# A change to a kernel

A Trainium2 kernel in Tile for eight cores. Each change is traced through the code before it is run; then its result is given, and at the end why.

## The inputs

From the reference program:

~~~python
kernel_name = 'mk_seq_preln_d2_jaxref_r4_888953'
~~~

The reference program's inputs, by name, type and shape, before any split over the cores:

~~~text
L0_attn_x: bfloat16 [8, 512, 256]
L0_attn_wq: bfloat16 [64, 256]
L0_attn_wk: bfloat16 [64, 256]
L0_attn_wv: bfloat16 [64, 256]
L0_attn_wo: bfloat16 [256, 64]
L0_ffn_gate_w: bfloat16 [8, 256]
L0_ffn_wg: bfloat16 [8, 256, 352]
L0_ffn_wu: bfloat16 [8, 256, 352]
L0_ffn_wd: bfloat16 [8, 352, 256]
L0_ffn_swg: bfloat16 [256, 704]
L0_ffn_swu: bfloat16 [256, 704]
L0_ffn_swd: bfloat16 [704, 256]
L1_attn_Wq: bfloat16 [256, 256]
L1_attn_bq: bfloat16 [256]
L1_attn_Wk: bfloat16 [256, 256]
L1_attn_bk: bfloat16 [256]
L1_attn_Wv: bfloat16 [256, 256]
L1_attn_bv: bfloat16 [256]
L1_attn_Wp: bfloat16 [256, 256]
L1_attn_bp: bfloat16 [256]
L1_ffn_W1: bfloat16 [8, 256, 1024]
L1_ffn_W2: bfloat16 [8, 1024, 256]
L1_ffn_Wg: bfloat16 [256, 8]
L1_ffn_bg: bfloat16 [8]
~~~

## The kernel

This version passes the check below. Parts that the changes do not touch are left out, as marked.

~~~python
import math
from contextlib import ExitStack
import concourse.bass as bass
import concourse.tile as tile
from concourse import mybir
BF = mybir.dt.bfloat16
F32 = mybir.dt.float32
I16 = mybir.dt.int16
ACT = mybir.ActivationFunctionType
ALU = mybir.AluOpType
AX = mybir.AxisListType
# ... lines 12 to 17 stand in the diff
def kernel(tc, ins, outs):
    with ExitStack() as stack:
        _body(tc, ins, outs, stack)
def _body(tc, ins, outs, stack):
    nc = tc.nc
    out = outs[0]
    V, S, G, T = nc.vector, nc.scalar, nc.gpsimd, nc.tensor
    H = (0, 1)
    const = stack.enter_context(tc.sbuf_pool(name="const", bufs=1))
    wts = stack.enter_context(tc.sbuf_pool(name="wts", bufs=1))
    work = stack.enter_context(tc.sbuf_pool(name="work", bufs=1))
    ps = stack.enter_context(tc.psum_pool(name="ps", bufs=2))
    psg = stack.enter_context(tc.psum_pool(name="psg", bufs=4))
    psa = stack.enter_context(tc.psum_pool(name="psa", bufs=2))
    stack.enter_context(tc.manual_schedule(engines={mybir.EngineType.PE}))
    def mm(shape, dt=F32, name="mm"):
        return ps.tile(shape, dt, name=name, tag="mm", padded_shape=None)
    def big(shape, dt=F32, name="gu"):
# ... lines 36 to 42 stand in the diff
    onesb = const.tile([P, P], BF, name="onesb")
    ident = const.tile([P, P], BF, name="ident")
    ones256 = const.tile([P, P], BF, name="ones256")
    identf = const.tile([P, P], F32, name="identf")
    warm = const.tile([P, 1], F32, name="warm")
    V.memset(onesb[:], 1.0)
    G.affine_select(out=ident[:], in_=onesb[:], pattern=[[-1, P]], compare_op=ALU.is_equal, fill=0.0, base=0, channel_multiplier=1)
    V.memset(warm[:], 0.0)
    S.activation(out=warm[:], in_=warm[:], func=ACT.Exp)
# ... lines 52 to 54 left out
    onesf = const.tile([P, 1], F32, name="onesf")
# ... lines 56 to 60 left out
    wkv = const.tile([P, 256], BF, name="wkv")
    wqq = const.tile([P, 256], BF, name="wqq")
# ... lines 63 to 66 left out
    wo = const.tile([P, 2, 64], BF, name="wo")
# ... lines 68 to 77 left out
    wg = wts.tile([P, 8, 2, 352], BF, name="wg")
    wu = wts.tile([P, 8, 2, 352], BF, name="wu")
    wd = wts.tile([P, 8, 3, 256], BF, name="wd")
    for e in range(0, 8, 2):
        nc.sync.dma_start(out=wg[:, e:e + 2], in_=ins["L0_ffn_wg"][e:e + 2].rearrange("e (k p) i -> p e k i", p=P))
        nc.sync.dma_start(out=wu[:, e:e + 2], in_=ins["L0_ffn_wu"][e:e + 2].rearrange("e (k p) i -> p e k i", p=P))
        nc.sync.dma_start(out=wd[32:128, e:e + 2, 2], in_=ins["L0_ffn_wd"][e:e + 2, 256:352, :].rearrange("e p d -> p e d"))
# ... lines 85 to 93 stand in the diff
                nc.sync.dma_start(out=b[32 * h:32 * h + 16, :], in_=ins["L1_attn_" + n].rearrange("(g h d) -> h d g", h=4, d=16)[h])
    bvb = const.tile([P, 256], BF, name="bvb")
    bpb = const.tile([P, 256], BF, name="bpb")
    bgb = const.tile([P, 8], BF, name="bgb")
    nc.sync.dma_start(out=bvb[:], in_=ins["L1_attn_bv"][None, :].to_broadcast([P, 256]))
# ... lines 99 to 102 left out
    W1 = wts.tile([P, 8, 2, 1024], BF, name="W1")
# ... lines 104 to 108 left out
    mprev = const.tile([P, P], BF, name="mprev")
    mnext = const.tile([P, P], BF, name="mnext")
    iot = const.tile([P, P], BF, name="iot")
    wqp = const.tile([P, 2, 16, 32], BF, name="wqp")
    wkp = const.tile([P, 2, 16, 32], BF, name="wkp")
# ... lines 114 to 120 stand in the diff
        G.iota(iot[:], pattern=[[1, P]], base=0, channel_multiplier=0, allow_small_or_imprecise_dtypes=True)
        G.memset(swd[0:64, 5, :], 0.0)
        G.memset(wd[0:32, :, 2, :], 0.0)
        G.affine_select(out=mprev[:], in_=onesb[:], pattern=[[1, P]], compare_op=ALU.is_ge, fill=0.0, base=0, channel_multiplier=-1)
        G.affine_select(out=mnext[:], in_=onesb[:], pattern=[[-1, P]], compare_op=ALU.is_ge, fill=0.0, base=0, channel_multiplier=1)
# ... lines 126 to 129 left out
    def rstd_of(var, nm):
        ve = work.tile([P, 2], F32, name="ve" + nm)
        rs = work.tile([P, 2], F32, name="rs" + nm)
        V.tensor_scalar(out=ve[:], in0=var, scalar1=1e-5, scalar2=None, op0=ALU.add)
        G.tensor_tensor(out=rs[:], in0=ve[:], in1=mhalf[:], op=ALU.pow)
        return ve, rs
    def stats(xt, nm):
        st = work.tile([P, 2, 6], F32, name="st" + nm)
        mv = work.tile([P, 2, 2], F32, name="mv" + nm)
        for t in range(2):
            V.bn_stats(out=st[:, t], in_=xt[:, t])
        for t in range(2):
            V.bn_aggr(out=mv[:, t], in_=st[:, t])
        return mv
    x1 = [work.tile([P, 2, 256], F32, name="x1_%d" % h, tag="xa%d" % h) for h in H]
    gTc = const.tile([P, 2, 8], F32, name="gTc")
# ... lines 146 to 157 stand in the diff
            for t in range(2):
                for k in range(2):
# ... lines 160 to 165 stand in the diff
            V.reciprocal(out=r2[:], in_=ve[:])
            V.tensor_scalar(out=nmu[:], in0=mv[:, :, 0], scalar1=-1.0, scalar2=None, op0=ALU.mult)
            r20.append(r2)
            nm0.append(nmu)
            rs0.append(rs)
        psw = big([P, P], F32, "psw")
        for k in range(2):
            T.matmul(psw[:], onesb[:], wT[:, 0, k], start=(k == 0), stop=(k == 1))
        sw = ph0.tile([P, P], F32, name="sw")
# ... lines 175 to 233 stand in the diff
        pg = mm([P, 8], F32, "pgm")
        for k in range(2):
            T.matmul(pg[:], ones256[:], g[:, k], start=(k == 0), stop=(k == 1))
        V.tensor_tensor(out=gc[:], in0=g[:], in1=pg[:, None, :].to_broadcast([P, 2, 8]), op=ALU.subtract)
    gT = const.tile([P, 2, 8], BF, name="gT")
    def gate_weights():
        pgw = mm([P, 2, 8], BF, "pgw")
        for k in range(2):
            T.transpose(pgw[:, k], gw[:, k * P:(k + 1) * P], ident[0:8, 0:8])
        V.tensor_copy(out=gT[:], in_=pgw[:])
# ... lines 244 to 256 stand in the diff
                T.matmul(pl[:, t], xf[:, k, t * P:(t + 1) * P], gc[:, k], start=(k == 0), stop=(k == 1))
        return pl
    def transposed(s, nm, tag, eng):
        pt = mm([P, 2, 256], BF, "pt" + nm)
        sT = work.tile([P, 2, 256], BF, name="sT" + nm, tag=tag)
        for t in range(2):
            for k in range(2):
                T.transpose(pt[:, k, t * P:(t + 1) * P], s[:, t, k * P:(k + 1) * P], ident[:])
        if eng is S:
            S.copy(out=sT[:], in_=pt[:])
# ... lines 267 to 293 stand in the diff
        for t in range(2):
# ... lines 295 to 314 stand in the diff
        exs = work.tile([P, 2, 8], F32, name="exs" + nm)
        zs = work.tile([P, 2], F32, name="zs" + nm)
        s2 = work.tile([P, 2], F32, name="s2" + nm)
        for t in range(2):
            S.activation(out=ex[:, t], in_=lg[:, t], func=ACT.Exp, scale=rs[:, t:t + 1], bias=nb[:, t:t + 1], accum_out=zs[:, t:t + 1])
        for t in range(2):
            V.scalar_tensor_tensor(out=exs[:, t], in0=ex[:, t], scalar=1.0, in1=selb[:, t], op0=ALU.mult, op1=ALU.mult, accum_out=s2[:, t:t + 1])
        V.scalar_tensor_tensor(out=s2[:], in0=zs[:], scalar=1e-20, in1=s2[:], op0=ALU.mult, op1=ALU.add)
        V.reciprocal(out=s2[:], in_=s2[:])
        w20[h] = work.tile([P, 2, 8, 2], BF, name="w2" + nm)
        G.tensor_tensor(out=exs[:], in0=exs[:], in1=s2[:, :, None].to_broadcast([P, 2, 8]), op=ALU.mult)
        G.tensor_copy(out=w20[h][:, :, :, 0], in_=exs[:])
        G.tensor_tensor(out=w20[h][:, :, :, 1], in0=exs[:], in1=w20[h][:, :, :, 0], op=ALU.subtract)
# ... lines 328 to 333 left out
        V.tensor_reduce(out=wsl[h][:], in_=pw[:], axis=AX.X, op=ALU.add)
    def gather_part(xg, g, xh, cap, per, c):
        n = per * cap
        for k in range(2):
            pg = mm([P, n], F32, "pga")
            for t in range(2):
                T.matmul(pg[:], xh[:, t, k * P:(k + 1) * P], g[:, t, c * per:(c + 1) * per, :].rearrange("p a b -> p (a b)"), start=(t == 0), stop=(t == 1))
            if k == 0:
                V.tensor_copy(out=xg[:, k, c * n:(c + 1) * n], in_=pg[:])
            else:
                S.copy(out=xg[:, k, c * n:(c + 1) * n], in_=pg[:])
    def glu(pg, pu, shape, out, nm):
        th = hp.tile([P] + shape, BF, name="th" + nm, tag="th", bufs=3)
        t1 = hp.tile([P] + shape, BF, name="t1" + nm, tag="t1", bufs=3)
        S.activation(out=th[:], in_=pg, func=ACT.Tanh, scale=0.5)
        V.scalar_tensor_tensor(out=t1[:], in0=th[:], scalar=1.0, in1=pg, op0=ALU.add, op1=ALU.mult)
        V.scalar_tensor_tensor(out=out, in0=t1[:], scalar=0.5, in1=pu, op0=ALU.mult, op1=ALU.mult)
    shT = [None, None]
    def shared_up(h, m):
        if m == 0:
            shT[h] = work.tile([P, 6, 256], BF, name="shT%d" % h, tag="shT")
        c0 = min(m * P, 576)
        p = big([P, 2, 256], F32, "sgu")
# ... lines 357 to 363 stand in the diff
            po0[h] = acc([P, 2, 256], F32, "po0")
        for t in range(2):
            T.matmul(po0[h][:, t], shT[h][:, m, t * P:(t + 1) * P], swd[:, m], start=(m == 0 and t == 0), stop=False, skip_group_check=True)
    def l0_gather(h, c):
        if c == 0:
            xg0[h] = work.tile([P, 2, 8 * C0], BF, name="xg0%d" % h, tag="xg%d" % h)
        gather_part(xg0[h], g0[h], xh1[h], C0, 4, c)
    def l0_flip(h, q):
        if q == 0:
            st0[h] = work.tile([C0, 8, 256], BF, name="st0%d" % h, tag="st%d" % h)
        pt = mm([C0, 4, 256], BF, "pst")
        for e in range(4):
            for t in range(2):
                T.transpose(pt[:, e, t * P:(t + 1) * P], g0[h][:, t, 4 * q + e, :], ident[:])
        if q == 0:
            S.copy(out=st0[h][:, 4 * q:4 * q + 4], in_=pt[:])
        else:
            V.tensor_copy(out=st0[h][:, 4 * q:4 * q + 4], in_=pt[:])
    def l0_experts(h, fill):
        hTs, ys = {}, {}
# ... lines 384 to 391 left out
            hTs[e] = hp.tile([P, 3, C0], BF, name="hT", tag="hT", bufs=3)
# ... lines 393 to 411 left out
        V.tensor_tensor(out=x2[h][:], in0=po0[h][:], in1=x1[h][:], op=ALU.add)
    bqf = const.tile([P, 4], F32, name="bqf")
    bkf = const.tile([P, 4], F32, name="bkf")
    def attn_weights(n):
# ... lines 416 to 421 left out
        else:
            S.activation(out=(wqp if n == "Wq" else wkp)[:, :, :, 0:16], in_=pt[:].rearrange("p k (h d) -> p k h d", d=16),
                         func=ACT.Copy, scale=1.0 / 16 if n == "Wq" else 1.0)
            G.tensor_scalar(out=(bqf if n == "Wq" else bkf)[:], in0=(bqs if n == "Wq" else bks)[:], scalar1=1.0 / 16 if n == "Wq" else 1.0, scalar2=None, op0=ALU.mult)
    qT = [work.tile([P, 4, 256], BF, name="qT%d" % h) for h in H]
    kT = [work.tile([P, 4, 256], BF, name="kT%d" % h) for h in H]
    xT2 = [None, None]
    def norm2(h):
        mv = stats(x2[h], "2%d" % h)
        _, rs = rstd_of(mv[:, :, 1], "2%d" % h)
        xh = work.tile([P, 2, 256], BF, name="xh2%d" % h, tag="xh%d" % h)
        for t in range(2):
            normed(x2[h], mv, rs, xh, None, t)
        xT2[h] = transposed(xh, "2%d" % h, "xT%d" % h, S)
# ... lines 436 to 442 stand in the diff
        V.tensor_scalar(out=qT[h][:, g], in0=p[:, 0], scalar1=bqf[:, g:g + 1], scalar2=None, op0=ALU.add)
        S.activation(out=kT[h][:, g], in_=p[:, 1], func=ACT.Identity, bias=bkf[:, g:g + 1], scale=1.0)
    def vv(h):
        pv = mm([P, 2, 256], F32, "pv")
# ... lines 447 to 451 left out
    pTs = {}
    exps = []
    def scores(i, j, u):
        pS = [big([P, 4, P], F32, "pS%d" % s) for s in range(2)]
        for g in range(4):
            for s in range(2):
# ... lines 458 to 467 stand in the diff
    oo = {}
    def attend_pv(i):
        js = [j for j in (i - 1, i, i + 1) if 0 <= j < 4]
        po = acc([P, 16, 17], F32, "poa")
        first = True
        for j in js:
            for s in range(4):
                for g in range(4):
                    hd = 4 * g + s
                    T.matmul(po[:, hd], pTs[i, j, s][:, g], vaug[j // 2][:, j % 2, hd, :], start=first, stop=(j == js[-1]), skip_group_check=True)
                    first = False
        rsum = hp.tile([P, 16], F32, name="rsum")
        V.tensor_copy(out=sums[:, i], in_=po[:, :, 16])
        V.reciprocal(out=rsum[:], in_=sums[:, i])
        o = hp.tile([P, 16, 16], BF, name="o")
        V.tensor_tensor(out=o[:], in0=po[:, :, 0:16], in1=rsum[:, :, None].to_broadcast([P, 16, 16]), op=ALU.mult)
        oo[i] = o
    def attend_proj(i):
        pt = mm([P, 2, P], BF, "pto")
        for k in range(2):
            T.transpose(pt[:, k], oo[i][:, 8 * k:8 * k + 8, :].rearrange("p a b -> p (a b)"), ident[:])
        oT = hp.tile([P, 2, P], BF, name="oT")
        V.tensor_copy(out=oT[:], in_=pt[:])
        pp = mm([P, 256], F32, "pproj")
# ... lines 492 to 503 stand in the diff
        mx = work.tile([P, 2], F32, name="mx" + nm)
        V.tensor_reduce(out=mx[:], in_=lg[:], axis=AX.X, op=ALU.max)
        selb = work.tile([P, 2, 8], BF, name="selb" + nm)
        V.tensor_tensor(out=selb[:], in0=lg[:], in1=mx[:, :, None].to_broadcast([P, 2, 8]), op=ALU.is_ge)
        sel1[h] = selb
        xh3[h] = work.tile([P, 2, 256], BF, name="xh" + nm, tag="xh%d" % h)
# ... lines 510 to 529 stand in the diff
            for e in (2 * pr, 2 * pr + 1):
# ... lines 531 to 538 stand in the diff
        def down(pr):
            py = mm([P, 256], F32, "py1")
            for m in range(8):
                for i, e in enumerate((2 * pr, 2 * pr + 1)):
                    T.matmul(py[64 * i:64 * i + 64], hTs[e][:, m], W2[:, e, m], start=(m == 0), stop=(m == 7))
            y = hp.tile([P, 256], BF, name="y1%d" % h, tag="y", bufs=3)
            V.tensor_copy(out=y[:], in_=py[:])
            ys[pr] = y
        def scatter(pr):
# ... lines 548 to 554 stand in the diff
        for pr in range(4):
            down(pr)
            if pr + 2 < 4:
# ... lines 558 to 577 stand in the diff
            nc.sync.dma_start(out=x3[h][:], in_=x1d[h][:, :, :])
# ... lines 579 to 585 stand in the diff
            zs = work.tile([P, 2, 3], F32, name="zs" + nm)
            V.tensor_copy(out=lg[:], in_=pl[:])
            for t in range(2):
                V.max(out=m8[:, t], in_=lg[:, t])
            V.scalar_tensor_tensor(out=zs[:, :, 2], in0=m8[:, :, 0], scalar=-1.0, in1=rs[:], op0=ALU.mult, op1=ALU.mult)
            for t in range(2):
                S.activation(out=ex[:, t], in_=lg[:, t], func=ACT.Exp, scale=rs[:, t:t + 1], bias=zs[:, t, 2:3], accum_out=zs[:, t, 0:1])
            for t in range(2):
                V.scalar_tensor_tensor(out=ex[:, t], in0=lg[:, t], scalar=m8[:, t, 1:2], in1=ex[:, t], op0=ALU.is_ge, op1=ALU.mult, accum_out=zs[:, t, 1:2])
                V.scalar_tensor_tensor(out=zs[:, t, 0:1], in0=zs[:, t, 0:1], scalar=1e-20, in1=zs[:, t, 1:2], op0=ALU.mult, op1=ALU.add)
                V.reciprocal(out=zs[:, t, 0:1], in_=zs[:, t, 0:1])
                V.tensor_scalar(out=ex[:, t], in0=ex[:, t], scalar1=zs[:, t, 0:1], scalar2=None, op0=ALU.mult)
            xh = work.tile([P, 2, 256], BF, name="xh" + nm, tag="xh%d" % h)
            for t in range(2):
                normed(xt, mv, rs, xh, None, t)
            xT1[h] = transposed(xh, nm, "xT%d" % h, S)
            for m in range(6):
                shared_up(h, m)
            for m in range(6):
                shared_down(h, m)
            V.tensor_tensor(out=x2[h][:], in0=po0[h][:], in1=xt[:], op=ALU.add)
            for e in range(8):
                for m in range(3):
# ... lines 609 to 613 left out
                    glu(p[:, 0], p[:, 1], [256], shT[h][:, m], "s")
                for t in range(2):
                    py = mm([P, 256], F32, "py")
                    for m in range(3):
                        T.matmul(py[:], shT[h][:, m, t * P:(t + 1) * P], wd[:, e, m], start=(m == 0), stop=(m == 2))
                    V.scalar_tensor_tensor(out=x2[h][:, t], in0=py[:], scalar=ex[:, t, e:e + 1], in1=x2[h][:, t], op0=ALU.mult, op1=ALU.add)
        for h in H:
            norm2(h)
            for g in range(4):
                qk(h, g)
            vv(h)
        for i in range(4):
            js = [j for j in (i - 1, i, i + 1) if 0 <= j < 4]
            n = len(js) * P
# ... lines 628 to 638 stand in the diff
                    for a, j in enumerate(js):
                        c = slice(a * P, (a + 1) * P)
                        if j == i:
                            V.tensor_copy(out=sc[:, c], in_=pS[:, c])
# ... lines 643 to 651 left out
                    for a, j in enumerate(js):
                        V.tensor_copy(out=pTs[i, j, s][:, g], in_=pt[:, a])
            attend_pv(i)
            attend_proj(i)
        for h in H:
# ... lines 657 to 663 stand in the diff
                V.scalar_tensor_tensor(out=lg[:, t], in0=pl[:, t], scalar=rs[:, t:t + 1], in1=bgb[:], op0=ALU.mult, op1=ALU.add)
            V.tensor_reduce(out=mx[:], in_=lg[:], axis=AX.X, op=ALU.max)
            V.tensor_tensor(out=lg[:], in0=lg[:], in1=mx[:, :, None].to_broadcast([P, 2, 8]), op=ALU.is_ge)
            xh = work.tile([P, 2, 256], BF, name="xh" + nm, tag="xh%d" % h)
            for t in range(2):
                normed(x3[h], mv, rs, xh, None, t)
            xT = transposed(xh, nm, "xT%d" % h, S)
            hT = work.tile([P, 8, 256], BF, name="hT" + nm, tag="st0")
            for e in range(8):
                for m in range(8):
                    ph = big([P, 256], F32, "phf")
                    for k in range(2):
                        T.matmul(ph[:], W1[:, e, k, m * P:(m + 1) * P], xT[:, k], start=(k == 0), stop=(k == 1))
                    S.activation(out=hT[:, m], in_=ph[:], func=ACT.Gelu_apprx_tanh)
                for t in range(2):
                    py = mm([P, 256], F32, "pyf")
# ... lines 680 to 687 stand in the diff
                f[0](*f[1:])
        return run
    x1d = [nc.dram_tensor("x1d%d" % h, [P, 2, 256], F32) for h in H]
# ... lines 691 to 714 stand in the diff
    fa[1].append((l0_gather, 1, 0))
    fa[2].append((l0_gather, 1, 1))
    fa[3].append((l0_flip, 1, 0))
    fa[4].append((l0_flip, 1, 1))
# ... lines 719 to 724 stand in the diff
    fb = {0: [(norm2, 0)],
          1: [(qk, 0, 0), (qk, 0, 1)],
          2: [(qk, 0, 2), (qk, 0, 3)],
          3: [(vv, 0), (scores, 0, 0, 0)],
# ... lines 729 to 733 left out
    norm2(1)
    for g in range(4):
        qk(1, g)
    vv(1)
# ... lines 738 to 767 stand in the diff
            cc.remote_dma_broadcast_einops(every[h], mine[h][:], remote_sem=recv, repeat="R p f -> S p R f")
            cc.wait_inc(recv, 16, acquire=[every[h]])
        for r in range(8):
            nc.sync.dma_start(out=out[r, 256 * h:256 * h + 256].rearrange("(t p) e -> p t e", p=P), in_=every[h][:, r].rearrange("p (t e) -> p t e", t=2))
~~~

## The check

Each version is built for the chip and then run in the instruction-level simulator with its race detector on. The run must end, and the outputs must be finite and agree with the reference within bounds. A version can fail by a data race, a semaphore race, a deadlock, NaN or inf, wrong values, a read of memory that it has not written, or a refusal by the build. The simulator fills memory that was never written with NaN and refuses most reads of bytes that still belong to an earlier tile. Tile gives a tile its slot at its first write; tiles of one tag take their slots in the order in which the code first writes them, while other ready work may be reordered; a deadlock over slots is found when the kernel is built.

## Change 1, to the kernel above

~~~diff
--- before.py
+++ after.py
@@ -12,6 +12,7 @@
 ALL = ("core_a", "core_b", "hbm")
 P = 128
 C0 = 112
+HARD = 4096.0
 C1 = 64
 def input_shard_spec():
     return {"L0_attn_x": (ALL, None, None)}
@@ -36,7 +37,7 @@
         return psg.tile(shape, dt, name=name, tag="gu")
     def acc(shape, dt=F32, name="acc"):
         return psa.tile(shape, dt, name=name, tag="acc")
-    x = [work.tile([P, 2, 256], BF, name="x%d" % h) for h in H]
+    x = [work.tile([P, 2, 256], BF, name="x%d" % h, tag="x%d" % h) for h in H]
     xr = ins["L0_attn_x"][0].rearrange("(t p) e -> p t e", p=P)
     for h in H:
         nc.sync.dma_start(out=x[h][:], in_=xr[:, 2 * h:2 * h + 2])
@@ -85,9 +86,10 @@
         for e1 in (e, e + 1):
             nc.sync.dma_start(out=wd[:, e1, 0:2], in_=ins["L0_ffn_wd"][e1, 0:256, :].rearrange("(k p) d -> p k d", p=P))
     wa = {}
-    for n in ("Wq", "Wk", "Wv", "Wp"):
-        wa[n] = const.tile([P, 2, 256], BF, name="a_" + n)
-        nc.sync.dma_start(out=wa[n][:], in_=ins["L1_attn_" + n].rearrange("(k p) e -> p k e", p=P))
+    every0 = const.tile([P, 8, 512], BF, name="every0")
+    for i, n in enumerate(("Wq", "Wk", "Wv", "Wp")):
+        wa[n] = every0[:, i, :].rearrange("p (k e) -> p k e", k=2)
+        nc.sync.dma_start(out=wa[n], in_=ins["L1_attn_" + n].rearrange("(k p) e -> p k e", p=P))
     with nc.allow_non_contiguous_dma(reason="256 bias values into strips"):
         for h in range(4):
             for b, n in ((bqs, "bq"), (bks, "bk")):
@@ -114,7 +116,7 @@
     wvT = const.tile([P, 2, 256], BF, name="wvT")
     wpT = const.tile([P, 2, 256], BF, name="wpT")
     vaug = [work.tile([P, 2, 16, 17], BF, name="vaug%d" % h) for h in H]
-    vio = const.tile([P, 4, 2, 8], F32, name="vio")
+    vio = const.tile([P, 6, 2, 8], F32, name="vio")
     def late_constants():
         V.tensor_copy(out=identf[:], in_=ident[:])
         G.affine_select(out=ltri[:], in_=onesb[:], pattern=[[1, P]], compare_op=ALU.is_gt, fill=0.0, base=0, channel_multiplier=-1)
@@ -146,12 +148,12 @@
     Wgc = const.tile([P, 2, 8], F32, name="Wgc")
     with tc.sbuf_pool(name="ph0", bufs=1, reuse_waits="tile") as ph0:
         wT = ph0.tile([P, 2, 2, P], BF, name="wT")
+        xT = [ph0.tile([P, 2, 256], BF, name="xT%d" % h) for h in H]
         ptr = [mm([P, 2, P], BF, "ptr") for _ in range(2)]
-        for i, w in enumerate((wkv, wqq)):
+        def flip_w(i, w):
             for k in range(2):
                 T.transpose(ptr[i][:, k], w[:, k * P:(k + 1) * P], ident[:])
             S.copy(out=wT[:, i], in_=ptr[i][:])
-        xT = [ph0.tile([P, 2, 256], BF, name="xT%d" % h) for h in H]
         nm0, r20, rs0 = [], [], []
         for h in H:
             pxT = big([P, 2, 256], BF, "pxT")
@@ -160,6 +162,8 @@
                     T.transpose(pxT[:, k, t * P:(t + 1) * P], x[h][:, t, k * P:(k + 1) * P], ident[:])
             mv = stats(x[h], "0%d" % h)
             S.copy(out=xT[h][:], in_=pxT[:])
+            if h == 0:
+                flip_w(0, wkv)
             ve, rs = rstd_of(mv[:, :, 1], "0%d" % h)
             r2 = work.tile([P, 2], F32, name="r2%d" % h)
             nmu = work.tile([P, 2], F32, name="nmu%d" % h)
@@ -175,59 +179,61 @@
         S.copy(out=sw[:], in_=psw[:])
         kvf = ph0.tile([P, 4, P], F32, name="kvf")
         vf = ph0.tile([P, 4, 64], F32, name="vf")
-        for h in H:
-            for t in range(2):
-                pkv = mm([P, P], F32, "pkv")
-                for k in range(2):
-                    T.matmul(pkv[:], xT[h][:, k, t * P:(t + 1) * P], wT[:, 0, k], start=(k == 0), stop=(k == 1))
-                i = 2 * h + t
-                V.scalar_tensor_tensor(out=kvf[:, i], in0=sw[:], scalar=nm0[h][:, t:t + 1], in1=pkv[:], op0=ALU.mult, op1=ALU.add)
-                S.activation(out=vf[:, i], in_=kvf[:, i, 64:128], func=ACT.Copy, scale=r20[h][:, t:t + 1])
-        pwo = big([64, 2, P], BF, "pwo")
-        for k in range(2):
-            T.transpose(pwo[:, k], wo[:, k], ident[:])
-        woT = ph0.tile([64, 256], F32, name="woT")
-        S.copy(out=woT[:], in_=pwo[:].rearrange("p a b -> p (a b)"))
-        pe = acc([64, 64], F32, "pe")
-        for i in range(4):
-            T.matmul(pe[:], vf[:, i], kvf[:, i, 0:64], start=(i == 0), stop=(i == 3))
-        mb = big([P, P], F32, "mb")
-        for k in range(2):
-            T.matmul(mb[:], ones256[:], wT[:, 1, k], start=(k == 0), stop=(k == 1))
-        eT = ph0.tile([64, 2, 64], F32, name="eT")
-        V.tensor_scalar(out=eT[:], in0=pe[:, None, :].to_broadcast([64, 2, 64]), scalar1=math.sqrt(3.0 / 64), scalar2=None, op0=ALU.mult)
         wc = ph0.tile([P, 2, P], F32, name="wc")
         wch = ph0.tile([P, 2, P], BF, name="wch")
         wcl = ph0.tile([P, 2, P], BF, name="wcl")
-        V.tensor_tensor(out=wc[:], in0=wT[:, 1], in1=mb[:, None, :].to_broadcast([P, 2, P]), op=ALU.subtract)
-        S.copy(out=wch[:], in_=wc[:])
-        G.tensor_tensor(out=wcl[:], in0=wc[:], in1=wch[:], op=ALU.subtract)
-        pm = acc([P, 256], F32, "pm")
-        T.matmul(pm[:], eT[:].rearrange("p a b -> p (a b)"), woT[:], start=True, stop=True)
-        qc = ph0.tile([P, 512], BF, name="qc")
-        qt = ph0.tile([P, 512], BF, name="qt")
-        pq = big([P, 512], F32, "pq")
-        n = 0
-        for w in (wch, wcl):
-            for k in range(2):
-                for h in H:
-                    T.matmul(pq[:, 256 * h:256 * h + 256], w[:, k], xT[h][:, k], start=(n == 0), stop=(n >= 6), skip_group_check=True)
+        pwo = big([64, 2, P], BF, "pwo")
+        woT = ph0.tile([64, 256], F32, name="woT")
+        for h in H:
+            pkv = acc([P, 2, P], F32, "pkv")
+            for t in range(2):
+                for k in range(2):
+                    T.matmul(pkv[:, t], xT[h][:, k, t * P:(t + 1) * P], wT[:, 0, k], start=(k == 0), stop=(k == 1))
+            for t in range(2):
+                i = 2 * h + t
+                V.scalar_tensor_tensor(out=kvf[:, i], in0=sw[:], scalar=nm0[h][:, t:t + 1], in1=pkv[:, t], op0=ALU.mult, op1=ALU.add)
+                S.activation(out=vf[:, i], in_=kvf[:, i, 64:128], func=ACT.Copy, scale=r20[h][:, t:t + 1])
+            if h == 0:
+                flip_w(1, wqq)
+                mb = mm([P, P], F32, "mb")
+                for k in range(2):
+                    T.matmul(mb[:], ones256[:], wT[:, 1, k], start=(k == 0), stop=(k == 1))
+                V.tensor_tensor(out=wc[:], in0=wT[:, 1], in1=mb[:, None, :].to_broadcast([P, 2, P]), op=ALU.subtract)
+                V.tensor_copy(out=wch[:], in_=wc[:])
+                G.tensor_tensor(out=wcl[:], in0=wc[:], in1=wch[:], op=ALU.subtract)
+        for k in range(2):
+            T.transpose(pwo[:, k], wo[:, k], ident[:])
+        S.copy(out=woT[:], in_=pwo[:].rearrange("p a b -> p (a b)"))
+        pe = mm([64, 64], F32, "pe")
+        for i in range(4):
+            T.matmul(pe[:], vf[:, i], kvf[:, i, 0:64], start=(i == 0), stop=(i == 3))
+        eT = ph0.tile([64, 2, 64], F32, name="eT")
+        V.tensor_scalar(out=eT[:], in0=pe[:, None, :].to_broadcast([64, 2, 64]), scalar1=math.sqrt(3.0 / 64), scalar2=None, op0=ALU.mult)
+        qc = [ph0.tile([P, 256], BF, name="qc%d" % h) for h in H]
+        qt = [ph0.tile([P, 256], BF, name="qt%d" % h) for h in H]
+        pq = [big([P, 256], F32, "pq") for h in H]
+        for h in H:
+            n = 0
+            for w in (wch, wcl):
+                for k in range(2):
+                    T.matmul(pq[h][:], w[:, k], xT[h][:, k], start=(n == 0), stop=(n == 3))
                     n += 1
-        S.copy(out=qt[64:128, :], in_=pq[64:128, :])
-        S.copy(out=qc[0:64, :], in_=pq[0:64, :])
+            S.copy(out=qt[h][64:128, :], in_=pq[h][64:128, :])
+            S.copy(out=qc[h][0:64, :], in_=pq[h][0:64, :])
+            V.tensor_tensor(out=qc[h][64:128, :], in0=pq[h][64:128, :], in1=qt[h][64:128, :], op=ALU.subtract)
         mh = ph0.tile([P, 256], BF, name="mh")
         ml = ph0.tile([P, 256], BF, name="ml")
         G.memset(ml[64:128, :], 0.0)
+        pm = mm([P, 256], F32, "pm")
+        T.matmul(pm[:], eT[:].rearrange("p a b -> p (a b)"), woT[:], start=True, stop=True)
         V.tensor_copy(out=mh[:], in_=pm[:])
         V.tensor_tensor(out=ml[0:64, :], in0=pm[0:64, :], in1=mh[0:64, :], op=ALU.subtract)
-        V.tensor_tensor(out=qc[64:128, :], in0=pq[64:128, :], in1=qt[64:128, :], op=ALU.subtract)
         late_constants()
         for h in H:
             for t in range(2):
-                po = mm([P, 256], F32, "po")
-                c = (2 * h + t) * P
-                T.matmul(po[:], qc[:, c:c + P], mh[:], start=True, stop=False)
-                T.matmul(po[:], qc[:, c:c + P], ml[:], start=False, stop=True)
+                po = big([P, 256], F32, "po")
+                T.matmul(po[:], qc[h][:, t * P:(t + 1) * P], mh[:], start=True, stop=False)
+                T.matmul(po[:], qc[h][:, t * P:(t + 1) * P], ml[:], start=False, stop=True)
                 V.scalar_tensor_tensor(out=x1[h][:, t], in0=po[:], scalar=rs0[h][:, t:t + 1], in1=x[h][:, t], op0=ALU.mult, op1=ALU.add)
     hp = stack.enter_context(tc.sbuf_pool(name="hp", bufs=2, reuse_waits="tile"))
     def centred(g, gc):
@@ -244,13 +250,17 @@
         centred(gT, gTc)
     def normed(xt, mv, rs, nm, tag, t):
         V.tensor_scalar(out=nm[:, t], in0=xt[:, t], scalar1=mv[:, t, 0:1], scalar2=rs[:, t:t + 1], op0=ALU.subtract, op1=ALU.mult)
-    def raw_logits(xt, gc, nm):
+    xfs = {}
+    def flipped(xt, nm):
         pt = big([P, 2, 256], F32, "pt" + nm)
         for t in range(2):
             for k in range(2):
                 T.transpose(pt[:, k, t * P:(t + 1) * P], xt[:, t, k * P:(k + 1) * P], identf[:])
         xf = hp.tile([P, 2, 256], F32, name="xf" + nm, tag="xf", bufs=1)
         S.copy(out=xf[:], in_=pt[:])
+        xfs[nm] = xf
+    def raw_logits(gc, nm):
+        xf = xfs[nm]
         pl = mm([P, 2, 8], F32, "pl" + nm)
         for t in range(2):
             for k in range(2):
@@ -267,27 +277,30 @@
         else:
             V.tensor_copy(out=sT[:], in_=pt[:])
         return sT
-    def places(selb, cap, nm, vcol):
+    def places(selb, cap, nm, checks):
         pp = mm([P, 2, 8], F32, "pp" + nm)
         T.matmul(pp[:], ltri[:], selb[:], start=True, stop=False, skip_group_check=True)
         T.matmul(pp[:, 1], onesb[:], selb[:, 0], start=False, stop=True, skip_group_check=True)
         posm = work.tile([P, 2, 8], F32, name="posm" + nm)
+        pos = work.tile([P, 2, 8], BF, name="pos" + nm)
         V.scalar_tensor_tensor(out=posm[:], in0=selb[:], scalar=-1000.0, in1=pp[:], op0=ALU.mult, op1=ALU.add)
-        ov = work.tile([P, 2, 8], F32, name="ov" + nm)
-        G.tensor_scalar(out=ov[:], in0=posm[:], scalar1=float(cap - 1000), scalar2=None, op0=ALU.is_ge)
-        G.tensor_tensor(out=vio[:, vcol], in0=ov[:], in1=selb[:], op=ALU.mult)
-        return posm
-    def one_hot(posm, cap, nm, tag):
-        g = work.tile([P, 2, 8, cap], BF, name="g" + nm, tag=tag)
-        for t in range(2):
-            for e in range(8):
-                V.tensor_scalar(out=g[:, t, e, :], in0=iot[:, 0:cap], scalar1=posm[:, t, e:e + 1], scalar2=1000.0, op0=ALU.subtract, op1=ALU.is_equal)
+        V.tensor_scalar(out=pos[:], in0=posm[:], scalar1=1000.0, scalar2=None, op0=ALU.add)
+        for col, c in checks:
+            ov = work.tile([P, 2, 8], F32, name="ov%s%d" % (nm, col))
+            G.tensor_scalar(out=ov[:], in0=posm[:], scalar1=float(c - 1000), scalar2=1.0 if c == C1 else HARD, op0=ALU.is_ge, op1=ALU.mult)
+            G.tensor_tensor(out=vio[:, col], in0=ov[:], in1=selb[:], op=ALU.mult)
+        return pos
+    def one_hot(pos, cap, nm, tag, g=None):
+        if g is None:
+            g = work.tile([P, 2, 8, cap], BF, name="g" + nm, tag=tag)
+        for t in range(2):
+            V.tensor_tensor(out=g[:, t], in0=iot[:, None, 0:cap].to_broadcast([P, 8, cap]), in1=pos[:, t, :, None].to_broadcast([P, 8, cap]), op=ALU.is_equal)
         return g
     x2 = [work.tile([P, 2, 256], F32, name="x2_%d" % h) for h in H]
     xh1, xT1, wsl, g0, st0, xg0, w20, sel0 = ([None, None] for _ in range(8))
     def l0_logits(h):
         nm = "1%d" % h
-        pl = raw_logits(x1[h], gTc, nm)
+        pl = raw_logits(gTc, nm)
         lg = work.tile([P, 2, 8], F32, name="lg" + nm)
         V.tensor_copy(out=lg[:], in_=pl[:])
         m8 = work.tile([P, 2, 8], F32, name="m8" + nm)
@@ -295,20 +308,29 @@
             V.max(out=m8[:, t], in_=lg[:, t])
         selb = work.tile([P, 2, 8], BF, name="selb" + nm)
         V.tensor_tensor(out=selb[:], in0=lg[:], in1=m8[:, :, 1:2].to_broadcast([P, 2, 8]), op=ALU.is_ge)
+        sel0[h] = (lg, m8, selb)
+    mr0 = [None, None]
+    def l0_stats(h):
+        nm = "1%d" % h
+        flipped(x1[h], nm)
         mv = stats(x1[h], nm)
         _, rs = rstd_of(mv[:, :, 1], nm)
+        mr0[h] = mv, rs
         xh1[h] = work.tile([P, 2, 256], BF, name="xh" + nm, tag="xh%d" % h)
-        sel0[h] = (lg, m8, selb, mv, rs)
     def l0_norm(h):
-        lg, m8, selb, mv, rs = sel0[h]
+        mv, rs = mr0[h]
         for t in range(2):
             normed(x1[h], mv, rs, xh1[h], None, t)
         xT1[h] = transposed(xh1[h], "h1%d" % h, "xT%d" % h, S)
     def l0_places(h):
         nm = "1%d" % h
-        lg, m8, selb, mv, rs = sel0[h]
-        posm = places(selb, C0, nm, h)
-        g0[h] = one_hot(posm, C0, nm, "g%d" % h)
+        lg, m8, selb = sel0[h]
+        pos = places(selb, C0, nm, [(h, C0)])
+        g0[h] = one_hot(pos, C0, nm, "g%d" % h)
+    def l0_weights(h):
+        nm = "1%d" % h
+        lg, m8, selb = sel0[h]
+        rs = mr0[h][1]
         nb = work.tile([P, 2], F32, name="nb" + nm)
         V.scalar_tensor_tensor(out=nb[:], in0=m8[:, :, 0], scalar=-1.0, in1=rs[:], op0=ALU.mult, op1=ALU.mult)
         ex = work.tile([P, 2, 8], F32, name="ex" + nm)
@@ -357,7 +379,13 @@
         for i, w in enumerate((swg, swu)):
             for k in range(2):
                 T.matmul(p[:, i], w[:, k, c0:c0 + P], xT1[h][:, k], start=(k == 0), stop=(k == 1))
-        glu(p[:, 0], p[:, 1], [256], shT[h][:, m], "s")
+        th = hp.tile([P, 256], BF, name="ths", tag="th", bufs=3)
+        t1 = hp.tile([P, 256], BF, name="t1s", tag="t1", bufs=3)
+        u = hp.tile([P, 256], BF, name="us", tag="oT")
+        S.activation(out=th[:], in_=p[:, 0], func=ACT.Tanh, scale=0.5)
+        S.activation(out=u[:], in_=p[:, 1], func=ACT.Copy, scale=0.5)
+        V.scalar_tensor_tensor(out=t1[:], in0=th[:], scalar=1.0, in1=p[:, 0], op0=ALU.add, op1=ALU.mult)
+        G.tensor_tensor(out=shT[h][:, m], in0=t1[:], in1=u[:], op=ALU.mult)
     po0 = [None, None]
     def shared_down(h, m):
         if m == 0:
@@ -436,7 +464,7 @@
         for t in range(2):
             G.tensor_tensor(out=x2[h][:, t], in0=x2[h][:, t], in1=bpb[:], op=ALU.add)
     def qk(h, g):
-        p = mm([P, 2, 256], F32, "pqk")
+        p = (mm if h == 0 else big)([P, 2, 256], F32, "pqk")
         for i, w in enumerate((wqp, wkp)):
             for k in range(2):
                 T.matmul(p[:, i], w[:, k, 4 * g:4 * g + 4, :].rearrange("p a b -> p (a b)"), xT2[h][:, k], start=(k == 0), stop=(k == 1))
@@ -458,10 +486,10 @@
                 r = slice(32 * (2 * u + s), 32 * (2 * u + s) + 32)
                 T.matmul(pS[s][:, g], kT[j // 2][r, g, (j % 2) * P:(j % 2 + 1) * P], qT[i // 2][r, g, (i % 2) * P:(i % 2 + 1) * P], start=True, stop=True)
         for s in range(2):
-            pT = hp.tile([P, 4, P], BF, name="pT", tag="pT", bufs=16)
+            pT = hp.tile([P, 4, P], BF, name="pT", tag="pT", bufs=15)
             exps.append(S.activation(out=pT[:], in_=pS[s][:], func=ACT.Exp))
             if i != j:
-                V.tensor_tensor(out=pT[:], in0=pT[:], in1=(mprev if j == i + 1 else mnext)[:, None, :].to_broadcast([P, 4, P]), op=ALU.mult)
+                (G if (i, j) in ((1, 0), (2, 1)) else V).tensor_tensor(out=pT[:], in0=pT[:], in1=(mprev if j == i + 1 else mnext)[:, None, :].to_broadcast([P, 4, P]), op=ALU.mult)
             pTs[i, j, 2 * u + s] = pT
     sums = work.tile([P, 4, 16], F32, name="sums")
     x3 = [work.tile([P, 2, 256], F32, name="x3_%d" % h, tag="xa%d" % h) for h in H]
@@ -492,12 +520,18 @@
         for k in range(2):
             T.matmul(pp[:], oT[:, k], wpT[:, k], start=(k == 0), stop=(k == 1))
         V.tensor_tensor(out=x3[i // 2][:, i % 2], in0=pp[:], in1=x2[i // 2][:, i % 2], op=ALU.add)
-    xh3, g1, xg1, st1, sel1 = ([None, None] for _ in range(5))
+    xh3, g1, xg1, st1, sel1, pos1 = ([None, None] for _ in range(6))
+    mr1 = [None, None]
+    def l1_stats(h):
+        nm = "3%d" % h
+        flipped(x3[h], nm)
+        mv = stats(x3[h], nm)
+        _, rs = rstd_of(mv[:, :, 1], nm)
+        mr1[h] = mv, rs
     def l1_logits(h):
         nm = "3%d" % h
-        mv = stats(x3[h], nm)
-        _, rs = rstd_of(mv[:, :, 1], nm)
-        pl = raw_logits(x3[h], Wgc, nm)
+        mv, rs = mr1[h]
+        pl = raw_logits(Wgc, nm)
         lg = work.tile([P, 2, 8], F32, name="lg" + nm)
         for t in range(2):
             V.scalar_tensor_tensor(out=lg[:, t], in0=pl[:, t], scalar=rs[:, t:t + 1], in1=bgb[:], op0=ALU.mult, op1=ALU.add)
@@ -510,20 +544,20 @@
         for t in range(2):
             normed(x3[h], mv, rs, xh3[h], None, t)
     def l1_places(h):
-        posm = places(sel1[h], C1, "3%d" % h, 2 + h)
-        g1[h] = one_hot(posm, C1, "3%d" % h, "g%d" % h)
+        pos1[h] = places(sel1[h], C1, "3%d" % h, [(2 + h, C1), (4 + h, 2 * C1)])
+        g1[h] = one_hot(pos1[h], C1, "3%d" % h, "g%d" % h)
     def l1_gather(h):
         xg1[h] = work.tile([P, 2, 8 * C1], BF, name="xg1%d" % h, tag="xg%d" % h)
         gather_part(xg1[h], g1[h], xh3[h], C1, 8, 0)
-    def l1_flip(h):
-        st1[h] = work.tile([P, 4, 256], BF, name="st1%d" % h, tag="st%d" % h)
+    def l1_flip(h, tag=None):
+        st1[h] = work.tile([P, 4, 256], BF, name="st1%d" % h, tag=tag or "st%d" % h)
         pt = mm([P, 4, 256], BF, "pst1")
         for pr in range(4):
             for t in range(2):
                 T.transpose(pt[:, pr, t * P:(t + 1) * P], g1[h][:, t, 2 * pr:2 * pr + 2, :].rearrange("p a b -> p (a b)"), ident[:])
         V.tensor_copy(out=st1[h][:], in_=pt[:])
-    mine = [work.tile([P, 512], BF, name="mine%d" % h) for h in H]
-    def l1_experts(h, fill):
+    mine = [work.tile([P, 512], BF, name="mine%d" % h, tag="x%d" % h) for h in H]
+    def l1_experts(h, fill, xg, st, finish):
         hTs, ys = {}, {}
         po = []
         def up(pr):
@@ -531,8 +565,8 @@
                 ph = big([P, 8, C1], F32, "ph1")
                 for m in range(8):
                     for k in range(2):
-                        T.matmul(ph[:, m], W1[:, e, k, m * P:(m + 1) * P], xg1[h][:, k, e * C1:(e + 1) * C1], start=(k == 0), stop=(k == 1))
-                hT = hp.tile([P, 8, C1], BF, name="hT1", tag="pT", bufs=16)
+                        T.matmul(ph[:, m], W1[:, e, k, m * P:(m + 1) * P], xg[:, k, e * C1:(e + 1) * C1], start=(k == 0), stop=(k == 1))
+                hT = hp.tile([P, 8, C1], BF, name="hT1", tag="pT", bufs=15)
                 gl = S.activation(out=hT[:], in_=ph[:], func=ACT.Gelu_apprx_tanh)
                 tc.add_manual_dep(gl.ins, exps[-1].ins.name, mybir.DependencyInfo(mybir.DependencyClass.NoSync, mybir.DependencyReason.DATA), reason="table order")
                 hTs[e] = hT
@@ -548,7 +582,7 @@
             if pr == 0:
                 po.append(acc([P, 2, 256], F32, "po1"))
             for t in range(2):
-                T.matmul(po[0][:, t], st1[h][:, pr, t * P:(t + 1) * P], ys[pr][:], start=(pr == 0 and t == 0), stop=(pr == 3), skip_group_check=True)
+                T.matmul(po[0][:, t], st[:, pr, t * P:(t + 1) * P], ys[pr][:], start=(pr == 0 and t == 0), stop=(pr == 3), skip_group_check=True)
         up(0)
         fill(0)
         up(1)
@@ -558,20 +592,21 @@
                 up(pr + 2)
             fill(pr + 1)
             scatter(pr)
-        V.tensor_tensor(out=mine[h][:].rearrange("p (t e) -> p t e", t=2), in0=po[0][:], in1=x3[h][:], op=ALU.add)
+        finish(po[0])
     def flag():
         ok = work.tile([P, 64], F32, name="ok")
         good = work.tile([P, 2], F32, name="good")
         sm = sums[:].rearrange("p a b -> p (a b)")
         V.tensor_scalar(out=ok[:], in0=sm, scalar1=1e-30, scalar2=None, op0=ALU.is_ge)
         V.scalar_tensor_tensor(out=ok[:], in0=sm, scalar=1e30, in1=ok[:], op0=ALU.is_le, op1=ALU.mult, accum_out=good[:, 0:1])
+        V.tensor_scalar(out=good[:, 0:1], in0=good[:, 0:1], scalar1=-HARD, scalar2=64 * HARD, op0=ALU.mult, op1=ALU.add)
         V.tensor_reduce(out=good[:, 1:2], in_=vio[:].rearrange("p a b c -> p (a b c)"), axis=AX.X, op=ALU.add)
-        V.scalar_tensor_tensor(out=good[:, 0:1], in0=good[:, 0:1], scalar=-1.0, in1=good[:, 1:2], op0=ALU.mult, op1=ALU.add)
         pf = mm([1, 1], F32, "pf")
-        T.matmul(pf[:], good[:, 0:1], onesf[:], start=True, stop=True)
+        for k in range(2):
+            T.matmul(pf[:], good[:, k:k + 1], onesf[:], start=(k == 0), stop=(k == 1))
         fl = work.tile([1, 1], mybir.dt.int32, name="fl")
-        V.tensor_scalar(out=fl[:], in0=pf[:], scalar1=float(64 * P), scalar2=None, op0=ALU.add)
-        return nc.values_load(fl[0:1, 0:1], min_val=0, max_val=1 << 20)
+        V.tensor_copy(out=fl[:], in_=pf[:])
+        return nc.values_load(fl[0:1, 0:1], min_val=0, max_val=1 << 28)
     def slow_path():
         for h in H:
             nm = "f%d" % h
@@ -579,7 +614,8 @@
             xt = x3[h]
             mv = stats(xt, nm)
             _, rs = rstd_of(mv[:, :, 1], nm)
-            pl = raw_logits(xt, gTc, nm)
+            flipped(xt, nm)
+            pl = raw_logits(gTc, nm)
             lg = work.tile([P, 2, 8], F32, name="lg" + nm)
             m8 = work.tile([P, 2, 8], F32, name="m8" + nm)
             ex = work.tile([P, 2, 8], F32, name="ex" + nm)
@@ -628,11 +664,11 @@
             for s in range(4):
                 r = slice(32 * s, 32 * s + 32)
                 for j in js:
-                    pTs[i, j, s] = hp.tile([P, 4, P], BF, name="pT", tag="pT", bufs=16)
+                    pTs[i, j, s] = hp.tile([P, 4, P], BF, name="pT", tag="pT", bufs=15)
                 for g in range(4):
                     pS = big([P, n], F32, "pSf")
                     sc = hp.tile([P, 512], F32, name="sc", tag="xf", bufs=1)
-                    pb = hp.tile([P, 512], BF, name="pb", tag="o")
+                    pb = hp.tile([P, 512], BF, name="pb", tag="pT", bufs=15)
                     mx = hp.tile([P, 2], F32, name="mxf", tag="rsum")
                     for a, j in enumerate(js):
                         T.matmul(pS[:, a * P:(a + 1) * P], qT[i // 2][r, g, (i % 2) * P:(i % 2 + 1) * P], kT[j // 2][r, g, (j % 2) * P:(j % 2 + 1) * P], start=True, stop=True)
@@ -657,7 +693,8 @@
             nm = "g%d" % h
             mv = stats(x3[h], nm)
             _, rs = rstd_of(mv[:, :, 1], nm)
-            pl = raw_logits(x3[h], Wgc, nm)
+            flipped(x3[h], nm)
+            pl = raw_logits(Wgc, nm)
             lg = work.tile([P, 2, 8], F32, name="lg" + nm)
             mx = work.tile([P, 2], F32, name="mx" + nm)
             for t in range(2):
@@ -680,8 +717,33 @@
                     for m in range(8):
                         T.matmul(py[:], hT[:, m, t * P:(t + 1) * P], W2[:, e, m], start=(m == 0), stop=(m == 7))
                     V.scalar_tensor_tensor(out=x3[h][:, t], in0=py[:], scalar=lg[:, t, e:e + 1], in1=x3[h][:, t], op0=ALU.mult, op1=ALU.add)
-        V.tensor_copy(out=mine[0][:].rearrange("p (t e) -> p t e", t=2), in_=x3[0][:])
-        G.memset(xg1[1][:], 0.0)
+        V.tensor_copy(out=halves(1), in_=x3[1][:])
+    def halves(h):
+        return mine[h][:].rearrange("p (t e) -> p t e", t=2)
+    def to_mine(h):
+        return lambda po: V.tensor_tensor(out=halves(h), in0=po[:], in1=x3[h][:], op=ALU.add)
+    def second_round():
+        for h in H:
+            nm = "r%d" % h
+            pos = work.tile([P, 2, 8], BF, name="pos" + nm)
+            V.tensor_scalar(out=pos[:], in0=pos1[h][:], scalar1=-float(C1), scalar2=None, op0=ALU.add)
+            one_hot(pos, C1, nm, None, g1[h])
+            xg = work.tile([P, 2, 8 * C1], BF, name="xg" + nm, tag="xg0")
+            gather_part(xg, g1[h], xh3[h], C1, 8, 0)
+            l1_flip(h, "st0")
+            def add(po, h=h):
+                if h == 0:
+                    V.tensor_tensor(out=x3[0][:], in0=po[:], in1=halves(0), op=ALU.add)
+                else:
+                    V.tensor_tensor(out=halves(1), in0=po[:], in1=halves(1), op=ALU.add)
+            l1_experts(h, filler({}), xg, st1[h], add)
+    def rare(bad):
+        l1_experts(1, filler({}), xg1[1], st1[1], to_mine(1))
+        with tc.If(bad >= int(HARD)) as much:
+            slow_path()
+        with much.Else():
+            second_round()
+        G.tensor_copy(out=halves(0), in_=x3[0][:])
     def filler(lists):
         def run(i):
             for f in lists.get(i, ()):
@@ -691,24 +753,28 @@
     for h in H:
         nc.sync.dma_start(out=x1d[h][:, :, :], in_=x1[h][:])
     gate_weights()
+    l0_stats(0)
+    l0_stats(1)
     l0_logits(0)
     l0_logits(1)
     l0_norm(0)
     l0_places(0)
     shared_up(0, 0)
     shared_up(0, 1)
+    l0_places(1)
+    l0_norm(1)
     l0_gather(0, 0)
     shared_up(0, 2)
+    l0_gather(0, 1)
     shared_up(0, 3)
-    l0_norm(1)
-    l0_gather(0, 1)
+    l0_weights(0)
     l0_flip(0, 0)
     shared_up(0, 4)
+    l0_weights(1)
     l0_slot_weights(0)
+    l0_flip(0, 1)
     shared_up(0, 5)
-    l0_places(1)
-    l0_flip(0, 1)
-    for m in range(6):
+    for m in range(4):
         shared_down(0, m)
     fa = {e: [(shared_up, 1, e)] for e in range(6)}
     fa[0].append((l0_slot_weights, 1))
@@ -719,6 +785,7 @@
     fa[5] += [(attn_weights, "Wq"), (attn_weights, "Wk")]
     fa[6] = [(attn_weights, "Wv"), (attn_weights, "Wp"), (centred, Wg, Wgc)]
     fa[7] = [(shared_down, 1, m) for m in range(3)]
+    fa[0] = [(shared_down, 0, 4), (shared_down, 0, 5)] + fa[0]
     l0_experts(0, filler(fa))
     for m in range(3, 6):
         shared_down(1, m)
@@ -738,30 +805,35 @@
     scores(1, 2, 0)
     scores(1, 2, 1)
     scores(2, 1, 0)
+    scores(2, 1, 1)
     attend_pv(1)
-    scores(2, 1, 1)
-    attend_proj(1)
     scores(2, 2, 0)
     scores(2, 2, 1)
+    attend_proj(1)
+    scores(2, 3, 0)
+    l1_stats(0)
+    scores(2, 3, 1)
     l1_logits(0)
-    scores(2, 3, 0)
-    scores(2, 3, 1)
+    scores(3, 3, 0)
+    attend_pv(2)
+    scores(3, 3, 1)
     l1_places(0)
-    attend_pv(2)
     scores(3, 2, 0)
     attend_proj(2)
     scores(3, 2, 1)
     l1_gather(0)
-    scores(3, 3, 0)
-    scores(3, 3, 1)
     l1_flip(0)
     attend_pv(3)
-    l1_experts(0, filler({0: [(attend_proj, 3)], 1: [(l1_logits, 1)], 2: [(l1_places, 1)], 3: [(l1_gather, 1)], 4: [(l1_flip, 1)]}))
-    bad = flag()
-    with tc.If(bad > 0):
-        slow_path()
-    l1_experts(1, filler({}))
-    every = [w[:].rearrange("p a b c -> p (a b c)")[:, 0:4096].rearrange("p (r f) -> p r f", r=8) for w in (wg, wu)]
+    state = {}
+    def early_flag():
+        state["bad"] = flag()
+    l1_experts(0, filler({0: [(attend_proj, 3)], 1: [(l1_stats, 1)], 2: [(l1_logits, 1)], 3: [(l1_places, 1)], 4: [(l1_gather, 1), (l1_flip, 1), (early_flag,)]}),
+               xg1[0], st1[0], to_mine(0))
+    with tc.If(state["bad"] > 0, preferred_fallthrough_block=False) as unusual:
+        rare(state["bad"])
+    with unusual.Else():
+        l1_experts(1, filler({}), xg1[1], st1[1], to_mine(1))
+    every = [every0[:], wg[:].rearrange("p a b c -> p (a b c)")[:, 0:4096].rearrange("p (r f) -> p r f", r=8)]
     for h in H:
         with tc.collective(replica_groups=[list(range(8))], shared_outs=[every[h]], sems=1) as cc:
             (recv,) = cc.sems
~~~

### Trace

1. Hunks in order.
- `HARD` is added. x gets tags "x0"/"x1", later shared with `mine`.
- `wa` becomes slices of `every0` (8 KiB per partition). vio grows to 6 columns.
- Phase 0 is reordered: `flip_w`, pkv moves to acc, pe/pm/mb move to mm, and pq is split per h.
- `flipped` is split from `raw_logits` (tag "xf", bufs=1).
- `places` returns BF `pos`; `one_hot` becomes a broadcast is_equal.
- L0 steps are split; shared_up gains `u` (tag "oT") and a GpSimd multiply.
- pqk for h=1 moves to big; pT goes to 15 bufs; two mask multiplies go to G.
- l1_stats, pos1, and `l1_experts` with xg/st/finish are new.
- `flag` is rescaled. slow_path loses its memset of `xg1[1]`.
- `second_round`, `rare`, and a nested If/Else are new. The main order changes.

2. Phase 0, "mm" (2 slots). The first writes run ptr[0] (`flip_w(0, wkv)` at h=0), ptr[1] (`flip_w(1, wqq)`), mb, pe, pm. mb needs ptr[0] back, and `S.copy(out=wT[:, i], in_=ptr[i][:])` ended that use. pe needs ptr[1], copied in `flip_w(1)`. pm needs mb, read once by V into wc. psw reads `wT[:, 0]`, written by `flip_w(0)` before it. The PE order contains no cycle.

3. Phase 0 accumulation. Can `pkv[:, t]` lose sums? For t=0, k=0 starts and k=1 stops. Then t=1 starts in the same bank. The start clears bits and not data (the Trainium skill, PSUM page), and t=0 is finished by then. pq[h] now has one tile per h with n = 0..3, so start and stop each fall once. `qc[h][64:128]` is read after `qt[h][64:128]` is written; rows 0:64 come from S. All 128 rows of qc are written, and ml is filled by the memset plus `ml[0:64]`.

4. x and mine share a one-slot tag. x[h] is last read in the x1 `scalar_tensor_tensor`. mine is first written in `finish`. Both are 1024 bytes. This holds.

5. one_hot. A selected token has posm = p - 1000, so pos = p, an integer at most 255 and exact in BF. An unselected one is at least 1000, above every iot value below 112 even after rounding. In the second round pos - 64 maps 64..127 to 0..63; lower values go negative and unselected ones stay above 900. Both operands are SBUF on V.

6. vio: columns 0,1 come from l0_places; 2,3 and 4,5 from `[(2 + h, C1), (4 + h, 2 * C1)]`. All six are written before `flag`, because `early_flag` sits in fill 4 and `l1_places, 1` in fill 3; `fill(pr + 1)` reaches 4. With 64 good sums, good[:,0] = -4096·64 + 64·4096 = 0, so bad = 0 normally.

7. `l0_stats(0)`, `l0_stats(1)`, then `l0_logits(0)`, with "xf" bufs=1. Is there a cycle? The second `S.copy` into xf needs the first xf released by raw_logits(0). PE order is transposes(0), transposes(1), logits(0). transposes(1) write big PSUM, not xf. logits(0) needs xf(0), gTc and an "mm" slot for pl, none of which waits for xf(1), so it runs and frees the slot.

8. pT with 15 slots. Before `attend_pv(1)` stand scores(1,0..2), which is 12 tiles, and now scores(2,1,0) and (2,1,1), 4 more: 16 > 15. Does the 16th block PE? The score matmuls write pS (4 slots). The 16th pT is needed by an exp, and `attend_pv(1)` needs only the first 12 pT. PE reaches it, frees slots, and the exp follows. Near `attend_pv(2)`: 12 + 2 = 14 fit. Where attend_pv(0) stands is in left-out lines; nothing printed in the hunk moves it.

9. shT (one slot): shared_down(0,4) and (0,5) move into fill 0. `fa[0] = [(shared_down, 0, 4), (shared_down, 0, 5)] + fa[0]` puts them before shared_up(1,0), so shT[0] is finished before shT[1] is written.

10. shared_up: `u` is SBUF, t1 is SBUF, so the GpSimd multiply touches no PSUM. The G mask multiplies act on SBUF pT too.

11. Branches. For outer If against Else: Else reads xg1[1], st1[1] and x3[1]. Does the If body take their slots? second_round uses `tag="xg0"` and `l1_flip(h, "st0")`, and the printed slow_path uses "st0" for hT. Tags "xg1" and "st1" stay untouched in the printed lines.

12. Inner If against Else: which tiles does second_round read that were made before the branch? Among them are pos1[h], g1[h], xh3[h], mine and x3. `gather_part(xg, g1[h], xh3[h], C1, 8, 0)` reads xh3[h]. That tile was made by `xh3[h] = work.tile(..., name="xh" + nm, tag="xh%d" % h)` in pool `work`, bufs=1.
 Who else takes tag "xh0"? slow_path does: `xh = work.tile([P, 2, 256], BF, name="xh" + nm, tag="xh%d" % h)`, written by `normed(xt, mv, rs, xh, None, t)`; norm2 does so again, and the "g" loop once more.

13. Code order: `with tc.If(bad >= int(HARD)) as much: slow_path()`, then `with much.Else(): second_round()`. The slow path's first write of the new "xh0" tile needs the single slot held by xh3[0]. A slot is released after all accessors of its tile, and one accessor, the second_round gather for h=0, is traced later, in the Else. An If block is scheduled as one unit, so the Else cannot come before the If body ends. The If body cannot end until `normed` has its slot.
 For h=0: normed(xh) waits on release of xh3[0]; that waits on the gather in the Else; the Else waits on the If. For h=1 the same holds with "xh1".
 Before the change the last reader of xh3[h] was `l1_gather`, ahead of any branch, so the slot was free on entry. The two branches exclude each other at run time, but slots are assigned while building over both bodies, and no printed line lets the two share a slot across an outside tile. Inputs that never enter the branch do not help.

14. Remaining: g1[h] is rewritten in place by `one_hot(pos, C1, nm, None, g1[h])`, and no printed slow_path line takes tag "g0"/"g1". st0 and xg0 were last read by l1_experts(0), outside. SBUF: every0 adds 4096 bytes over the four wa tiles; shared mine saves 2048 and the 16th pT 1024; the total cannot be formed from printed lines.

15. Weighing: the ordinary path closes at every place tried. The one open chain is tag "xh0", held by xh3[0] for a reader in the Else while the preceding If body needs the same single slot. It is independent of the data and would be met while building, as a slot deadlock. The remaining doubt is whether the builder treats exclusive branches more loosely. Forecast: deadlock.

Verdict before the run: it deadlocks (chance of passing: 30 in 100).

### Result

The version deadlocked.

~~~text
concourse.bass_interp.DeadlockException: Deadlock detected!
Tile xhf0_2632 (needed by I-2633, InstTensorScalarPtr from kernel.py::252) is waiting for a slot of tag 'xh0' of pool 'work' (bufs=1); all of that tag's slots are held by xh30_1811.
Tile xhf1_3090 (needed by I-3091, InstTensorScalarPtr from kernel.py::252) is waiting for a slot of tag 'xh1' of pool 'work' (bufs=1); all of that tag's slots are held by xh31_2242.
If the tiles on a line above must be live at the same time, raise bufs= for their tag or give some of them another tag.
Core 0, ins I-2637, InstMatmult from kernel.py::274 deadlocked waiting for instruction I-2633, InstTensorScalarPtr from kernel.py::252 to complete in instruction I-2637
Core 0, ins I-2638, InstMatmult from kernel.py::274 deadlocked waiting for instruction I-2633, InstTensorScalarPtr from kernel.py::252 to complete in instruction I-2638
Core 0, ins I-2638, InstMatmult from kernel.py::274 deadlocked waiting for instruction I-2637, InstMatmult from kernel.py::274 to start in instruction I-2638
Core 0, ins I-2639, InstMatmult from kernel.py::274 deadlocked waiting for instruction I-2638, InstMatmult from kernel.py::274 to start in instruction I-2639
Core 0, ins I-2640, InstMatmult from kernel.py::274 deadlocked waiting for instructi
~~~

## Trying a fix

Step 13 found it: `xhf0` and `xhf1` want tags 'xh0', 'xh1', held by `xh30` and `xh31` for `second_round`. Recomputing there from `x3` and `mr1` needs no longer life or space. Also, `l1_flip(h, "st0")` rebinds `st1[1]` before `unusual.Else()` is traced; it is saved first.

~~~diff
--- before.py
+++ after.py
@@ -730,5 +730,8 @@
             one_hot(pos, C1, nm, None, g1[h])
             xg = work.tile([P, 2, 8 * C1], BF, name="xg" + nm, tag="xg0")
-            gather_part(xg, g1[h], xh3[h], C1, 8, 0)
+            xh = work.tile([P, 2, 256], BF, name="xh" + nm, tag="xh%d" % h)
+            for t in range(2):
+                normed(x3[h], mr1[h][0], mr1[h][1], xh, None, t)
+            gather_part(xg, g1[h], xh, C1, 8, 0)
             l1_flip(h, "st0")
             def add(po, h=h):
@@ -830,8 +833,9 @@
     l1_experts(0, filler({0: [(attend_proj, 3)], 1: [(l1_stats, 1)], 2: [(l1_logits, 1)], 3: [(l1_places, 1)], 4: [(l1_gather, 1), (l1_flip, 1), (early_flag,)]}),
                xg1[0], st1[0], to_mine(0))
+    late = (xg1[1], st1[1])
     with tc.If(state["bad"] > 0, preferred_fallthrough_block=False) as unusual:
         rare(state["bad"])
     with unusual.Else():
-        l1_experts(1, filler({}), xg1[1], st1[1], to_mine(1))
+        l1_experts(1, filler({}), *late, to_mine(1))
     every = [every0[:], wg[:].rearrange("p a b c -> p (a b c)")[:, 0:4096].rearrange("p (r f) -> p r f", r=8)]
     for h in H:
~~~

The last reader of `xh3[h]` is again `l1_gather`, before every branch, so both slots are free on entry. `x3[1]` is unchanged and `x3[0]` is rewritten only after its gather. The saved `st1[1]` keeps the ordinary arm on a tile written before the branch. No SBUF is added. A second hidden fault in the nested arms or in the left-out lines remains the risk. Chance of passing: 77 in 100.

The patched version passed the check.

The run confirms that both patched parts together pass the build and the simulator; it was not run on a chip, and no run tested either part alone. Nothing printed shows which arm the run took, so the pass does not show that `second_round` computes right values. The patch cures the fault and keeps the change, and `second_round` repeats the `normed` work. "needs no longer life" is false for the tiles in `mr1`, whose last reader is now `second_round`; no printed later tile asks for their slots.

## Why change 1 failed

The rule is Tile's: a slot is released only after every traced accessor, and an If body is scheduled as one unit. The run shows that an exclusive arm gets no exemption. Before the change, every printed reader of `xh3` came ahead of the branch.

The second rule is Python's: tracing runs the bodies of both arms, so a list entry rebound in one arm stays rebound for the next.

On a chip. The build stops while the instructions are being ordered, so no program exists and nothing reaches a chip.

The trace in hindsight. Steps 12 and 13 decided it, with the right tags and holders; the message settles step 15's doubt about exclusive arms.

Step 11 is false where it says of the outer branch "Else reads xg1[1], st1[1]" and closes on tags: when that Else is traced, `l1_flip(h, "st0")` for h=1 has already rebound `st1[1]` to a new "st0" tile, written in the inner Else alone. The patched version removes this with `late = (xg1[1], st1[1])`, saved before the branch; what that fault alone would report was not run.

Step 15's "The ordinary path closes at every place tried" and its "one open chain" fall with step 11, because with bad = 0 the outer Else is the arm that runs.

Step 12 is false on x3: in the failing version `second_round` only writes `x3[0]`, and the read is `G.tensor_copy(out=halves(0), in_=x3[0][:])` in `rare`, after the inner branch. Step 1's "two mask multiplies" are those of two (i, j) pairs, two in each `scores` call. Neither slip touches the cause.

Step 8's attend_pv(0) and step 14's space total rested on left-out lines.

To carry over. When a change makes a later arm, or code after the branch, read a tile made before the branch, check whether an earlier arm allocates a tile under the same tag with no other slot to take. Check also whether tracing an earlier arm rebinds a Python list entry that code traced later reads.
